# Pacing of the row gathers on the Pool queue, and the order of spread and query matmuls on TensorE, in both edge layers

A Trainium2 kernel in raw Bass, reviewed for correctness before it was run.

## The reference

~~~python
import numpy as np
import jax
import jax.numpy as jnp
def _softmax(x, axis=-1):
    return jax.nn.softmax(x, axis=axis)
def _gelu(x):
    return jax.nn.gelu(x, approximate=True)
def _silu(x):
    return jax.nn.silu(x)
def _sigmoid(x):
    return jax.nn.sigmoid(x)
def _layernorm(x, axis=-1, eps=1e-05):
    m = jnp.mean(x, axis=axis, keepdims=True)
    v = jnp.var(x, axis=axis, keepdims=True)
    return (x - m) / jnp.sqrt(v + eps)
def _scatter_add(tgt, idx, src, axis=0):
    return tgt.at[idx].add(src)
def _segment_sum(src, seg, n):
    return jax.ops.segment_sum(src, seg, n)
kernel_name = 'mk_gnn_preln_d2_gnn_r16_19786e'
def setup_inputs(seed: int=0):
    np.random.seed(seed)
    _w = jnp.asarray
    def _rec_inputs():
        import jax
        import jax.numpy as jnp
        _gk = jax.random.key(seed)
        x = -0.0001978 + 0.9998 * jax.random.normal(jax.random.fold_in(_gk, 1), (6250, 128), jnp.float32)
        _s = jax.random.randint(jax.random.fold_in(_gk, 2), (100000,), 0, 6250, jnp.int32)
        _d = jax.random.randint(jax.random.fold_in(_gk, 3), (100000,), 0, 6250, jnp.int32)
        _loop = jnp.arange(6250, dtype=jnp.int32)
        src = jnp.concatenate([_s, _d, _loop])
        dst = jnp.concatenate([_d, _s, _loop])
        _o = jnp.argsort(dst, stable=True)
        src = src[_o]
        dst = dst[_o]
        return (x, src, dst)
    x, src, dst = _rec_inputs()
    def _L0_gnn_setup():
        import jax, jax.numpy as jnp
        import numpy as np
        N_NODES = 3125
        N_EDGES = 50000
        D_MODEL = 128
        N_HEAD = 8
        key = jax.random.key(seed)
        k_e, k_x, k_q, k_k, k_v = jax.random.split(key, 5)
        bound = float(np.sqrt(6.0 / (D_MODEL + D_MODEL)))
        return {'edge_index': jax.random.randint(k_e, (2, N_EDGES), 0, N_NODES, dtype=jnp.int64), 'embeds': jax.random.normal(k_x, (N_NODES, D_MODEL), dtype=jnp.float32), 'Wq': jax.random.uniform(k_q, (D_MODEL, D_MODEL), jnp.float32, -bound, bound), 'Wk': jax.random.uniform(k_k, (D_MODEL, D_MODEL), jnp.float32, -bound, bound), 'Wv': jax.random.uniform(k_v, (D_MODEL, D_MODEL), jnp.float32, -bound, bound), 'gamma': jnp.ones((D_MODEL,), jnp.float32), 'beta': jnp.zeros((D_MODEL,), jnp.float32), 'n_head': N_HEAD}
    _L0_gnn_all = _L0_gnn_setup()
    _L0_gnn_in = {k: v for k, v in _L0_gnn_all.items() if k in ('Wq', 'Wk', 'Wv', 'gamma', 'beta')}
    del _L0_gnn_all
    def _L1_gnn_setup():
        import jax, jax.numpy as jnp
        import numpy as np
        N_NODES = 2500
        N_EDGES = 40000
        D_FEAT = 128
        key = jax.random.key(seed)
        k1, k2, k3, k4 = jax.random.split(key, 4)
        x = jax.random.normal(k1, (N_NODES, D_FEAT), dtype=jnp.float32)
        beta = jax.random.uniform(k2, (1,), dtype=jnp.float32)
        row = jax.random.randint(k3, (N_EDGES,), 0, N_NODES)
        col = (row + 1 + jax.random.randint(k4, (N_EDGES,), 0, N_NODES - 1)) % N_NODES
        edge_index = jnp.stack([row, col]).astype(jnp.int64)
        return {'x': x, 'beta': beta, 'edge_index': edge_index}
    _L1_gnn_all = _L1_gnn_setup()
    _L1_gnn_in = {k: v for k, v in _L1_gnn_all.items() if k in ('beta',)}
    del _L1_gnn_all
    return {'x': x, 'src': src, 'dst': dst, 'L0_gnn_Wq': _L0_gnn_in['Wq'], 'L0_gnn_Wk': _L0_gnn_in['Wk'], 'L0_gnn_Wv': _L0_gnn_in['Wv'], 'L0_gnn_gamma': _L0_gnn_in['gamma'], 'L0_gnn_beta': _L0_gnn_in['beta'], 'L1_gnn_beta': _L1_gnn_in['beta']}
def reference(x, src, dst, L0_gnn_Wq, L0_gnn_Wk, L0_gnn_Wv, L0_gnn_gamma, L0_gnn_beta, L1_gnn_beta):
    import jax
    import jax.numpy as jnp
    def _L0_gnn_ref(edge_index, embeds, Wq, Wk, Wv, gamma, beta, n_head):
        import jax, jax.numpy as jnp
        import numpy as np
        N_NODES = 3125
        N_EDGES = 50000
        D_MODEL = 128
        N_HEAD = 8
        rows, cols = (edge_index[0], edge_index[1])
        nvar, d_model = embeds.shape
        evar = rows.shape[0]
        hd = d_model // n_head
        rowE = embeds[rows]
        colE = embeds[cols]
        qE = (rowE @ Wq).reshape(evar, n_head, hd)
        kE = (colE @ Wk).reshape(evar, n_head, hd)
        vE = (colE @ Wv).reshape(evar, n_head, hd)
        att = jnp.einsum('ehd,ehd->eh', qE, kE)
        att = jnp.clip(att, -10.0, 10.0)
        expAtt = jnp.exp(att)
        attNorm = jax.ops.segment_sum(expAtt, rows, num_segments=nvar)[rows]
        att = expAtt / (attNorm + 1e-08)
        resE = (att[..., None] * vE).reshape(evar, d_model)
        res = jax.ops.segment_sum(resE, rows, num_segments=nvar)
        res = res + embeds
        mean = jnp.mean(res, axis=-1, keepdims=True)
        var = jnp.mean(jnp.square(res - mean), axis=-1, keepdims=True)
        res = (res - mean) * jax.lax.rsqrt(var + 1e-06) * gamma + beta
        return res
    def _L1_gnn_ref(x, beta, edge_index):
        import jax, jax.numpy as jnp
        import numpy as np
        N_NODES = 2500
        N_EDGES = 40000
        D_FEAT = 128
        num_nodes = x.shape[0]
        row, col = (edge_index[0], edge_index[1])
        loop = jnp.arange(num_nodes, dtype=row.dtype)
        row = jnp.concatenate([row, loop])
        col = jnp.concatenate([col, loop])
        norm = jnp.linalg.norm(x, axis=1)
        alpha = jnp.sum(x[row] * x[col], axis=1) / (norm[row] * norm[col])
        alpha = alpha * beta[0]
        amax = jax.ops.segment_max(alpha, row, num_segments=num_nodes)
        alpha = jnp.exp(alpha - amax[row])
        denom = jax.ops.segment_sum(alpha, row, num_segments=num_nodes)
        alpha = alpha / denom[row]
        out = jax.ops.segment_sum(alpha[:, None] * x[col], row, num_segments=num_nodes)
        return out
    edge_index = jnp.stack([src, dst])
    h = jnp.maximum(_layernorm(x, axis=-1), 0.0)
    x = x + _L0_gnn_ref(edge_index, h, L0_gnn_Wq, L0_gnn_Wk, L0_gnn_Wv, L0_gnn_gamma, L0_gnn_beta, 8)
    h = jnp.maximum(_layernorm(x, axis=-1), 0.0)
    x = x + _L1_gnn_ref(h, L1_gnn_beta, edge_index)
    return x
_drawn_inputs = setup_inputs
def setup_inputs(seed=0):
    import zlib
    import numpy as np
    out = dict(_drawn_inputs(seed))
    spreads = {'L0_gnn_gamma': (1.0, 0.2), 'L0_gnn_beta': (0.0, 0.1)}
    factors = {}
    for name, (base, spread) in spreads.items():
        noise = np.random.default_rng([zlib.crc32(name.encode()), seed]).standard_normal(out[name].shape)
        drawn = base * np.exp(spread * noise) if base else spread * noise
        out[name] = jnp.asarray(drawn.astype(out[name].dtype))
    for name, factor in factors.items():
        out[name] = (out[name] * factor).astype(out[name].dtype)
    return out
~~~

## The kernel before

This version passed the check below.

Parts that the change does not touch are left out, as marked.

~~~python
import concourse.bass as bass
from concourse import mybir
from contextlib import ExitStack
P = 128
N = 6250
D = 128
HEADS = 8
HD = D // HEADS
E = 206250
NBLK = (N + P - 1) // P
NPAD = NBLK * P
NBUK = NBLK + 1
TAIL = N - (NBLK - 1) * P
LASTB = NBLK - 1
STEP = 10
CHUNK = 90
SPC = CHUNK // STEP
SIGN_AT, STAGE_AT, ROWS_AT, ADDR_AT, HOT_AT, ROWI_AT = 1, 3, 5, 7, 3, 8
WHOLE_AT = (1,)
MULTIPLIED = CHUNK // STEP - len(WHOLE_AT)
TURN_AT, PROJECT_AT, MEANS_AT, SQUARES_AT = (0, 4), (2, 6), (5, 6, 7), 9
LEAD, PEEL = 2, 2
QT = 2
CSTORE = 3
NCHUNK = 18
COLS = NCHUNK * CHUNK
LASTROW = E - (P - 1) * COLS
PAD_SRC = P * NBLK
BATCH = 10
BATCHES = CHUNK // BATCH
BRING = 3
GT = 4
GE = GT * P
ROW = 16
OWN = 1 << (P * CHUNK + NBUK * (ROW - 1) + ROW * P - 1).bit_length()
CG = (P * CHUNK + NBUK * (ROW - 1) + ROW * P - 1) // (ROW * P)
UPG = 2
UW = GE // UPG
UNITS = (E + NBLK * (ROW - 1 + UW - 1)) // UW
GROUPS = -(-UNITS // UPG)
UNITS = UPG * GROUPS
TPU = GT // UPG
NT = GT * GROUPS
WORDS = NT * P
ROOM = CG * P * ROW
PACK = 256
RING0 = 8
NEAR = 4
SLABS = -(-NT // P)
WHOLE = NT // P
REST = NT - WHOLE * P
LOADS = ((0, 4), (4, 8), (8, SLABS))
FILL_STEP = (N - SLABS * P) // (P - 1)
RING1 = 12
SOON = 4
IDS0, IDS1 = 8, 4
TRIO = 3
FOUR = 4
PART = 7
PARTS = NBLK // PART
EARLY = 4
AW0 = D + HEADS
AW1 = D + 1
TW = D + 2
f32 = mybir.dt.float32
bf16 = mybir.dt.bfloat16
i32 = mybir.dt.int32
ALU = mybir.AluOpType
ACT = mybir.ActivationFunctionType
AX_X = mybir.AxisListType.X
ds = bass.ds
def need(eng, semaphore, value):
    if isinstance(value, int) and value <= 0:
        return
    eng.wait_ge(semaphore, value)
class Chain:
    def __init__(self, eng, semaphore):
        self.eng, self.semaphore, self.count = eng, semaphore, 0
    def __call__(self, instruction):
        self.count += 1
        instruction.then_inc(self.semaphore, 1)
        self.eng.wait_ge(self.semaphore, self.count)
def over(ap, n):
    return ap.unsqueeze(2).broadcast_to((ap.shape[0], ap.shape[1], n))
def under(ap, n):
    return ap.unsqueeze(1).broadcast_to((ap.shape[0], n, ap.shape[1]))
def sort_and_project(nc, mem, dram, ins):
    src, dst, x, wq, wk, wv, gamma, beta, cos_beta = ins
    with ExitStack() as ctx:
        def sb(name, shape, dt=f32):
            return ctx.enter_context(nc.sbuf_tensor(name, shape, dt))
        def sem(name):
            return ctx.enter_context(nc.semaphore(name))
        iota, ident, x_sb, q_sb = mem["iota"], mem["ident"], mem["x"], mem["q"]
        h_sb = mem["h"][:, 0:NBLK * D].rearrange("p (t f) -> p t f", f=D)
        slots, loc_f, blkid, gb_sb, cb_sb = mem["slots"], mem["loc"], mem["blkid"], mem["gb"], mem["cb"]
        PS = mem["psum"]
        ends = sb("ends", [P, 2 * COLS], i32)
        src_i, dst_i = ends[:, 0:COLS], ends[:, COLS:2 * COLS]
# ... lines 100 to 143 left out
        edges = sb("edges", [NBUK, NCHUNK])
        rows = sb("rows", [NBUK, NCHUNK])
        before = sb("before", [NBUK, NCHUNK])
        first = sb("first", [NBUK, NCHUNK])
# ... lines 148 to 196 left out
        s_offd = sem("s_offd")
        s_row = [sem("s_row0"), sem("s_row1")]
        s_rank = sem("s_rank")
        s_ranked = sem("s_ranked")
# ... lines 201 to 236 left out
        def after(t, r, n):
            t, r = (t + (r + n) // 2 if r + n >= 2 else t), (r + n) % 2
            return None if isinstance(t, int) and t >= NCHUNK // 2 else (t, r)
        def tiles_of(t, r, half):
            if isinstance(t, int) and not 1 <= t < NCHUNK // 2 - 1:
                return None
            s = 2 * r + half
# ... lines 244 to 252 left out
        def _(sp):
# ... lines 254 to 275 left out
            for r in range(2):
                sp.dma_start(offrow[:, r:r + 1, :], dram["offs"][:, r:r + 1, :]).then_inc(s_row[r], 16)
            def stores(t, r):
                for half in range(2):
# ... lines 280 to 291 left out
            def loads(t, r):
                if not (isinstance(t, int) and t == NCHUNK // 2 - 1):
                    sp.wait_ge(s_rank, SPC * (2 * t + r) + 1)
                    sp.dma_start(offrow[:, r:r + 1, :], dram["offs"][:, ds(2 * t + r + 2, 1), :]).then_inc(s_row[r], 16)
                stores(t, r)
            every_chunk(sp, loads)
# ... lines 298 to 302 left out
        @block.gpsimd
        def _(pool):
            nc.gpsimd.iota(bucket_no, [[1, NBUK], [0, CHUNK]], base=0, channel_multiplier=0,
                           allow_small_or_imprecise_dtypes=True).then_inc(s_const, 1)
# ... lines 307 to 316 left out
            nc.gpsimd.iota(rho[:, :], [[P * ROW, CG]], base=0, channel_multiplier=ROW,
                           allow_small_or_imprecise_dtypes=True).then_inc(s_const, 1)
            pool.wait_ge(s_pool, 5)
            nc.gpsimd.affine_select(out=tri[:, :], in_=tri[:, :], compare_op=ALU.is_gt, fill=0.0,
                                    base=0, pattern=[[1, P]], channel_multiplier=-1).then_inc(s_const, 1)
# ... lines 322 to 327 left out
            nc.gpsimd.affine_select(out=bidiag[:, :], in_=bidiag[:, :], compare_op=ALU.not_equal, fill=1.0,
                                    base=0, pattern=[[-1, P]], channel_multiplier=1).then_inc(s_pool, 1)
            pool.wait_ge(s_pool, 6)
            nc.gpsimd.affine_select(out=bidiag[:, :], in_=bidiag[:, :], compare_op=ALU.not_equal, fill=-1.0,
                                    base=1, pattern=[[-1, P]], channel_multiplier=1).then_inc(s_pool, 1)
            pool.wait_ge(s_pool, 7)
            nc.gpsimd.affine_select(out=bidiag[:, :], in_=bidiag[:, :], compare_op=ALU.not_equal, fill=1.0,
                                    base=-NBLK, pattern=[[N, P]], channel_multiplier=1).then_inc(s_const, 1)
            nc.gpsimd.iota(filler, [[PACK, SLABS * P]], base=0, channel_multiplier=FILL_STEP * PACK,
                           allow_small_or_imprecise_dtypes=True).then_inc(s_filler, 1)
            pool.wait_ge(s_filled, 32)
            nc.gpsimd.iota(row_no, [[1, CG * P]], base=0, channel_multiplier=0,
                           allow_small_or_imprecise_dtypes=True).then_inc(s_const, 1)
            def scatters(t, r):
                pool.wait_ge(s_addr, 2 * t + r + 1)
                pool.wait_ge(s_stage, 2 * t + r + 1)
                need(pool, s_scat[1 - r], 16 * CG * (t + r))
                pool.sem_inc(s_go, 1)
                for g in range(CG):
                    pool.indirect_dma_start(
                        out=words_of, out_offset=bass.IndirectOffsetOnAxis(ap=addr[:, r, g:g + 1], axis=0),
                        in_=stage[:, r, g * ROW:(g + 1) * ROW], in_offset=None).then_inc(s_scat[r], 16)
            for r in range(2):
                scatters(0, r)
            with pool.Fori(1, NCHUNK // 2) as t:
                for r in range(2):
                    scatters(t, r)
            for r in range(2):
                pool.wait_ge(s_scat[r], 16 * CG * (NCHUNK // 2))
        @block.tensor
        def _(pe):
# ... lines 359 to 369 left out
            nc.tensor.matmul(base_ps, tri[0:NBUK, 0:NBUK], bk[:, 1:2], start=True, stop=True)
            nc.tensor.matmul(first_ps, tri[0:NBUK, 0:NBUK], rows[:, :], start=True, stop=True).then_inc(s_base, 1)
            pe.wait_ge(s_delta, 1)
            nc.tensor.matmul(step_ps, bidiag[0:NBUK, 0:NBUK], delta[:, :], start=True, stop=True).then_inc(s_step, 1)
# ... lines 374 to 379 left out
            def rank(t, r, m):
                ch = 2 * t + r
                need(pe, s_ranked, SPC * ch + m)
                if m == 0:
                    pe.wait_ge(s_hot, NCHUNK + ch + 1)
                    pe.wait_ge(s_row[r], 16 * t + 16)
                    nc.tensor.matmul(rank_ps, ones_2[:, :], offrow[:, r, :], start=True, stop=False)
                else:
# ... lines 388 to 451 left out
        def _(act):
# ... lines 453 to 485 left out
            def chunk(t, r):
                ch, following = 2 * t + r, after(t, r, 1)
                act.wait_ge(s_pknow, ch + 1)
                for b in range(BATCHES):
                    k, q = b % BRING, BATCHES * ch + b
                    for half in range(2):
                        tiles = tiles_of(t, r, half)
                        if tiles and b == TURN_AT[half]:
# ... lines 494 to 501 left out
                            last.then_inc(s_hnow, 1)
                    if b not in WHOLE_AT:
                        act.wait_ge(s_equal, q + 1)
                        for c in range(BATCH):
# ... lines 506 to 508 left out
                    if b == STAGE_AT and r == 1:
                        stage_rows(t, 0)
                    elif b == STAGE_AT and not (isinstance(t, int) and t == 0):
                        stage_rows(t - 1, 1)
                    if following and b == SIGN_AT:
# ... lines 514 to 534 left out
        def _(dve):
# ... lines 536 to 577 left out
            link(ts(n_i[:, 1, :], n_i[:, 0, :], ROW.bit_length() - 1, None, lsr))
            nc.vector.tensor_copy(rows[:, :], n_i[:, 1, :]).then_inc(s_gcount, 1)
            dve.wait_ge(s_gcount, 1)
            link(nc.vector.reduce_sum(bk[:, 0:1], edges[:, :], AX_X))
# ... lines 582 to 693 left out
            tt(x_sb[:, :, :], x_sb[:, :, :], under(gb_sb[:, 1, :], NBLK), ALU.add).then_inc(s_shifted, 1)
            dve.wait_ge(s_shifted, 1)
def walk(eng, step, ring, first=-2, drain=4, peel=1):
    whole = (GROUPS - ring) // ring
    for i in range(first, peel * ring):
        step(i, i % ring, i // ring)
    with eng.Fori(peel, whole) as t:
        for u in range(ring):
            step(ring * t + u, u, t)
    for i in range(ring * whole, GROUPS + drain):
        step(i, i % ring, i // ring)
def inside(g):
    return not isinstance(g, int) or 0 <= g < GROUPS
class BlockNumbers:
    def __init__(self, nc, eng, blkid, ring, span, ahead):
        self.nc, self.eng, self.blkid = nc, eng, blkid
        self.ring, self.span, self.ahead = ring, span, ahead
        self.turn, self.part, self.first, self.held = None, None, None, ()
    def __call__(self, i, u, t, h):
        part = u // self.span
        if self.turn is not t or self.part != part:
            a = self.ring * t + self.span * part + self.ahead
            n = self.span
            if isinstance(t, int):
                b = min(a + n, GROUPS)
                a = max(a, 0)
                n = b - a
            _, self.held = self.nc.values_load_multi_w_load_instructions(
                self.blkid[0:1, ds(UPG * a, UPG * n)], engines=[self.eng.engine], min_val=0, max_val=LASTB,
                skip_runtime_bounds_check_because="counted from the sorted units")
            self.turn, self.part, self.first = t, part, a
        k = i + self.ahead - self.first if isinstance(t, int) else u % self.span
        return self.held[UPG * k + h]
def words_in(dram, a, b):
    return dram["sorted"][a * P * P:b * P * P].rearrange("(k q c) -> q k c", q=P, c=P)
def last_words(dram):
    return dram["sorted"][WHOLE * P * P:WORDS].rearrange("(q c) -> q c", c=P)
def gather_groups(pool, ring, table, G, idx, s_idx, s_read, s_gat, s_go):
    def step(i, u, t):
        if not inside(i):
            return
        pool.wait_ge(s_idx, i + 1)
        need(pool, s_read, i - ring + 1)
        pool.sem_inc(s_go, 1)
        for j in range(GT):
            pool.indirect_dma_start(out=G[:, u, j, :], out_offset=None, in_=table,
                                    in_offset=bass.IndirectOffsetOnAxis(ap=idx[:, u, j:j + 1], axis=0)
                                    ).then_inc(s_gat[u], 16)
    walk(pool, step, ring, first=0, drain=0)
def rows_of_groups(sp, ring, rows, s_spread, s_row, dram):
    parts = ring // FOUR
    def load(t, h, n=FOUR):
        sp.dma_start(rows[0:n, h, :], dram["loc_rows"][ds(ring * t + FOUR * h, n), :]).then_inc(s_row[h], 16)
    for h in range(parts):
        load(0, h)
    with sp.Fori(1, GROUPS // ring) as t:
        for h in range(parts):
            sp.wait_ge(s_spread, ring * (t - 1) + FOUR * (h + 1))
            load(t, h)
    t = GROUPS // ring
    for h in range(parts):
        n = min(FOUR, GROUPS - ring * t - FOUR * h)
        if n > 0:
            sp.wait_ge(s_spread, ring * (t - 1) + FOUR * (h + 1))
            load(t, h, n)
def spread_row(pe, nc, ring, g_u, g_t, out, pick_row, rows, s_row, s_spread):
    h = g_u // FOUR
    pe.wait_ge(s_row[h], 16 * (g_t + 1))
    nc.tensor.matmul(out, pick_row[:, g_u % FOUR, :], rows[:, h, :], start=True, stop=True).then_inc(s_spread, 1)
def layer0_edges(nc, mem, dram):
    with ExitStack() as ctx:
        def sb(name, shape, dt=f32):
            return ctx.enter_context(nc.sbuf_tensor(name, shape, dt))
        def sem(name):
            return ctx.enter_context(nc.semaphore(name))
        iota, ident, q_sb = mem["iota"], mem["ident"], mem["q"]
        slots, loc_f, blkid, acc = mem["slots"], mem["loc"], mem["blkid"], mem["acc"]
        acc = acc[:, 0:NBLK * AW0]
        part_no = mem["part_no"]
        PS = mem["psum"]
        G = sb("kv_rows", [P, RING0, GT, 2 * D])
        idx = sb("idx_ring", [P, RING0, GT], i32)
        hot = sb("hot0", [P, NEAR, GE])
        hotT = sb("hotT0", [P, NEAR, GE])
        rows = sb("rows0", [FOUR, RING0 // FOUR, GE], bf16)
        pick_row = mem["pick_row"]
        by_tile = sb("by_tile", [P, SLABS, P], bf16)
        prod = sb("prod0", [P, GE])
# ... lines 782 to 784 left out
        Q_ps = [PS[:, 512 * k:512 * k + GE] for k in range(NEAR)]
        B_ps = [PS[:, 512 * k:512 * k + GE] for k in (4, 5)]
        S_ps = [PS[:, 512 * k:512 * k + UPG * AW0].rearrange("p (h f) -> p h f", h=UPG) for k in (6, 7)]
        tile_ps = PS[:, 0:SLABS * P].rearrange("p (k e) -> p k e", e=P)
# ... lines 789 to 795 left out
        s_idx = sem("s_idx0")
        s_gat = [sem(f"s_gat0_{k}") for k in range(RING0)]
        s_go = sem("s_go0")
        s_part = sem("s_part0")
        s_turned = sem("s_turned0")
        s_bytile = sem("s_bytile0")
        s_stored = sem("s_stored0")
        s_row = [sem(f"s_row0_{k}") for k in range(RING0 // FOUR)]
        s_pick = sem("s_pick")
        s_spread = sem("s_spread0")
        s_hot = sem("s_hot0")
        s_hotT = sem("s_hotT0")
        s_q = sem("s_q0")
        s_prod = sem("s_prod0")
# ... lines 810 to 819 left out
        def _(sp):
# ... lines 821 to 827 left out
            sp.wait_ge(s_stored, 32)
            rows_of_groups(sp, RING0, rows, s_spread, s_row, dram)
        @block.gpsimd
        def _(pool):
            nc.gpsimd.iota(part_no[:, :], [[0, 1]], base=0, channel_multiplier=1,
                           allow_small_or_imprecise_dtypes=True).then_inc(s_part, 1)
            gather_groups(pool, RING0, dram["kv"], G, idx, s_idx, s_vx, s_gat, s_go)
        @block.scalar
        def _(act):
            def indices(g, u):
                if inside(g):
                    nc.scalar.copy(idx[:, u, :], slots[:, ds(GT * g, GT)]).then_inc(s_idx, 1)
            act.wait_ge(s_decoded, 1)
            for g in range(RING0):
                indices(g, g)
            act.wait_ge(s_turned, 1)
            nc.scalar.activation(by_tile[:, 0:whole, :], tile_ps[:, 0:whole, :], ACT.Copy).then_inc(s_bytile, 1)
            nc.scalar.activation(by_tile[0:rest, whole, :], tile_ps[0:rest, whole, :], ACT.Copy).then_inc(s_bytile, 1)
            def step(i, u, t):
                if inside(i):
                    v = u % NEAR
                    act.wait_ge(s_clip, i + 1)
                    need(act, s_sum, i + 1 - NEAR)
                    nc.scalar.activation(vx[:, v, :, D:AW0], clip[:, v, :].rearrange("p (j h) -> p j h", h=HEADS),
                                         ACT.Exp).then_inc(s_ex, 1)
                    indices(i + RING0, u)
            walk(act, step, RING0, first=0, drain=0)
        @block.tensor
        def _(pe):
            for n, (a, b) in enumerate(LOADS):
                pe.wait_ge(s_words[n], 32 if b == SLABS else 16)
                for k in range(a, b):
                    w = min(P, NT - k * P)
                    last = nc.tensor.transpose(word_ps[:, k, 0:w], words[0:w, k, :], ident[0:w, 0:w])
                last.then_inc(s_across, 1)
            pe.wait_ge(s_decoded, len(LOADS))
            for k in range(SLABS):
                w = min(P, NT - k * P)
                last = nc.tensor.transpose(tile_ps[0:w, k, :], loc_f[:, k * P:k * P + w], ident[:, :])
            last.then_inc(s_turned, 1)
            pe.wait_ge(s_bytile, 2)
            pe.wait_ge(s_pick, 1)
            block_3_on = BlockNumbers(nc, pe, blkid, RING0, IDS0, 3)
            def step(i, u, t):
                if inside(i + 5):
                    need(pe, s_hotT, i + 4)
                    spread_row(pe, nc, RING0, (u + 5) % RING0, t + (u + 5) // RING0, B_ps[(u + 5) % 2],
                               pick_row, rows, s_row, s_spread)
                if inside(i + 3):
                    k = (u + 3) % NEAR
                    blks = [block_3_on(i, u, t, h) for h in range(UPG)]
                    pe.wait_ge(s_hotT, i + 4)
                    need(pe, s_prod, i + 4 - NEAR)
                    for j in range(GT):
                        last = nc.tensor.matmul(Q_ps[k][:, j * P:(j + 1) * P], hotT[:, k, j * P:(j + 1) * P],
                                                q_sb[:, ds(blks[j // TPU], 1), :].rearrange("p o f -> p (o f)"),
                                                start=True, stop=True)
                    last.then_inc(s_q, 1)
                if inside(i - 3):
                    k = (u - 3) % NEAR
                    pe.wait_ge(s_vx, i - 2)
                    pe.wait_ge(s_hot, i - 2)
                    need(pe, s_acc, UPG * (i - 4))
                    for j in range(GT):
                        last = nc.tensor.matmul(S_ps[(u - 3) % 2][:, j // TPU, :], hot[:, k, j * P:(j + 1) * P],
                                                vx[:, k, j, :], start=(j % TPU == 0), stop=(j % TPU == TPU - 1))
                    last.then_inc(s_sum, 1)
            walk(pe, step, RING0, first=-5, drain=3)
        @block.vector
        def _(dve):
            nc.vector.tensor_copy(pick_row[:, :, :], over(ident[0:FOUR, 0:FOUR], P)).then_inc(s_pick, 1)
            link = Chain(dve, s_v)
            flat_ps = word_ps.rearrange("p k e -> p (k e)")
            for n, (a, b) in enumerate(LOADS):
                a, b = a * P, min(b * P, NT)
                dve.wait_ge(s_across, n + 1)
                link(nc.vector.tensor_copy(slots[:, a:b], flat_ps[:, a:b]))
                link(nc.vector.tensor_scalar(loc_f[:, a:b].bitcast(i32), slots[:, a:b], PACK - 1, None, ALU.bitwise_and))
                link(nc.vector.tensor_scalar(loc_f[:, a:b], loc_f[:, a:b].bitcast(i32), -1.0, None, ALU.add))
                nc.vector.tensor_scalar(slots[:, a:b], slots[:, a:b], PACK.bit_length() - 1, None,
                                        ALU.logical_shift_right).then_inc(s_decoded, 1)
            nc.vector.memset(acc[:, :], 0.0).then_inc(s_zero, 1)
            dve.wait_ge(s_zero, 1)
            dve.wait_ge(s_part, 1)
            block_4_back = BlockNumbers(nc, dve, blkid, RING0, IDS0, -4)
            def add_unit(i, u, t, h):
                g = i - 4
                blk = block_4_back(i, u, t, h)
                if h == 0:
                    dve.wait_ge(s_sum, g + 1)
                need(dve, s_acc, UPG * g + h)
                sums = acc[:, ds(blk * AW0, AW0)]
                nc.vector.tensor_tensor(sums, sums, S_ps[u % 2][:, h, :], ALU.add).then_inc(s_acc, 1)
            def step(i, u, t):
                if inside(i + 4):
                    k = u % NEAR
                    dve.wait_ge(s_spread, i + 5)
                    need(dve, s_q, i + 5 - NEAR)
                    nc.vector.tensor_scalar(hotT[:, k, :], B_ps[u % 2], part_no[:, 0:1], None,
                                            ALU.is_equal).then_inc(s_hotT, 1)
                if inside(i):
                    dve.wait_ge(s_gat[u], 16 * GT * (t + 1))
                    dve.wait_ge(s_q, i + 1)
                    need(dve, s_red, i)
# ... lines 932 to 934 left out
                if inside(i - 2):
# ... lines 936 to 939 left out
                    nc.vector.tensor_tensor(v[:, :, 0:D].rearrange("p j (h d) -> p j h d", d=HD),
                                            G[:, (u - 2) % RING0, :, D:2 * D].rearrange("p j (h d) -> p j h d", d=HD),
                                            v[:, :, D:AW0].unsqueeze(3).broadcast_to((P, GT, HEADS, HD)),
                                            ALU.mult).then_inc(s_vx, 1)
# ... lines 944 to 959 left out
                if inside(i - 4):
                    add_unit(i, u, t, 1)
            walk(dve, step, RING0, first=-4, drain=4)
def between_layers(nc, mem, dram):
    with ExitStack() as ctx:
        def sb(name, shape, dt=f32):
            return ctx.enter_context(nc.sbuf_tensor(name, shape, dt))
        def sem(name):
            return ctx.enter_context(nc.semaphore(name))
# ... lines 969 to 994 left out
        def _(sp):
            rows = dram["h1"].rearrange("(t p) f -> p t f", p=P)
            for n, (a, b) in enumerate(halves):
                sp.wait_ge(s_tab, n + 1)
                sp.dma_start(rows[:, a:b, :], table[:, a:b, :]).then_inc(s_h1, 16)
            sp.wait_ge(s_h1, 32)
        @block.scalar
# ... lines 1002 to 1092 left out
def layer1_edges(nc, mem, dram):
    with ExitStack() as ctx:
        def sb(name, shape, dt=f32):
            return ctx.enter_context(nc.sbuf_tensor(name, shape, dt))
        def sem(name):
            return ctx.enter_context(nc.semaphore(name))
# ... lines 1099 to 1103 left out
        PS = mem["psum"]
        G = sb("h_rows", [P, RING1, GT, TW])
        idx = sb("idx_ring1", [P, RING1, GT], i32)
        loc_b = sb("loc_b", [P, NT], bf16)
        iota_j = sb("iota_j", [P, P, GT], bf16)
        rows = sb("rows1", [FOUR, RING1 // FOUR, GE], bf16)
        pick_row = mem["pick_row"]
        hot = sb("hot1", [P, RING1, P, GT], bf16)
        prod = sb("prod1", [P, GE])
# ... lines 1113 to 1123 left out
        Q_ps = [PS[:, 512 * k:512 * k + GE] for k in (0, 1)]
        B_ps = [PS[:, 512 * k:512 * k + GE] for k in (2, 3)]
        L_ps = [PS[:, 512 * k:512 * k + GE] for k in (4, 5)]
        S_ps = [PS[:, 512 * k:512 * k + UPG * AW1].rearrange("p (h f) -> p h f", h=UPG) for k in (6, 7)]
        E_ps = [PS[:, 512 * k + 384:512 * k + 384 + GT] for k in (6, 7)]
        s_idx = sem("s_idx1")
        s_gat = [sem(f"s_gat1_{k}") for k in range(RING1)]
        s_go = sem("s_go1")
        s_row = [sem(f"s_row1_{k}") for k in range(RING1 // FOUR)]
        s_spread = sem("s_spread1")
        s_locb = sem("s_locb")
        s_hot = sem("s_hot1")
        s_hotT = sem("s_hotT1")
        s_q = sem("s_q1")
        s_prod = sem("s_prod1")
# ... lines 1139 to 1154 left out
        def _(sp):
            rows_of_groups(sp, RING1, rows, s_spread, s_row, dram)
        @block.gpsimd
        def _(pool):
            gather_groups(pool, RING1, dram["h1"], G, idx, s_idx, s_sum, s_gat, s_go)
        @block.scalar
        def _(act):
            def indices(g, u):
                if inside(g):
                    nc.scalar.copy(idx[:, u, :], slots[:, ds(GT * g, GT)]).then_inc(s_idx, 1)
            for g in range(RING1):
                indices(g, g)
            def scaled(out, u, scale):
                for j in range(GT):
                    last = nc.scalar.activation(out[:, j * P:(j + 1) * P], hot[:, u, :, j],
                                                ACT.Copy, scale=scale[:, j:j + 1])
                return last
            def step(i, u, t):
                if inside(i):
                    act.wait_ge(s_prod, i + 1)
                    need(act, s_below, i + 1 - RING1)
                    nc.scalar.activation(logit[:, u, :], cosb[:, u % SOON, :], ACT.Identity,
                                         bias=cb[:, 1:2]).then_inc(s_logit, 1)
                    indices(i + RING1, u)
                if inside(i - 7):
                    k = (u - 7) % SOON
                    act.wait_ge(s_below, i - 6)
                    nc.scalar.activation(wgt[:, k, :], below[:, k, :], ACT.Exp).then_inc(s_wgt, 1)
                if inside(i - 1):
                    act.wait_ge(s_logit, i)
                    act.wait_ge(s_hot, i)
                    need(act, s_L, i - TRIO)
                    scaled(hotl[:, (u - 1) % TRIO, :], (u - 1) % RING1,
                           logit[:, (u - 1) % RING1, :]).then_inc(s_hotl, 1)
                if inside(i - 7):
                    act.wait_ge(s_wgt, i - 6)
                    need(act, s_sum, i - 6 - TRIO)
                    scaled(hotw[:, (u - 7) % TRIO, :], (u - 7) % RING1, wgt[:, k, :]).then_inc(s_hotw, 1)
                if inside(i - 5):
                    act.wait_ge(s_fall, UPG * (i - 4))
                    nc.scalar.activation(corr[:, (u - 5) % RING1, :], fall[:, (u - 5) % SOON, :],
                                         ACT.Exp).then_inc(s_corr, 1)
            walk(act, step, RING1, first=0, drain=7)
        @block.tensor
        def _(pe):
            block_1_on = BlockNumbers(nc, pe, blkid, RING1, IDS1, 1)
            def step(i, u, t):
                if inside(i + 4):
                    need(pe, s_hotT, i + 3)
                    spread_row(pe, nc, RING1, (u + 4) % RING1, t + (u + 4) // RING1, B_ps[u % 2],
                               pick_row, rows, s_row, s_spread)
                if inside(i + 1):
                    k = (u + 1) % 2
                    blks = [block_1_on(i, u, t, h) for h in range(UPG)]
                    pe.wait_ge(s_hotT, i + 2)
                    need(pe, s_prod, i)
                    for j in range(GT):
                        last = nc.tensor.matmul(Q_ps[k][:, j * P:(j + 1) * P],
                                                hotT[:, (u + 1) % RING1, j * P:(j + 1) * P],
                                                q_sb[:, ds(blks[j // TPU], 1), :].rearrange("p o f -> p (o f)"),
                                                start=True, stop=True)
                    last.then_inc(s_q, 1)
                if inside(i - 2):
                    pe.wait_ge(s_hotl, i - 1)
                    need(pe, s_gmax, i - 3)
                    for j in range(GT):
                        last = nc.tensor.transpose(L_ps[u % 2][:, j * P:(j + 1) * P],
                                                   hotl[:, (u - 2) % TRIO, j * P:(j + 1) * P], ident[:, :])
                    last.then_inc(s_L, 1)
                if inside(i - 5):
                    n = (u - 5) % RING1
                    pe.wait_ge(s_newtop, UPG * (i - 4))
                    need(pe, s_below, i - 6)
                    need(pe, s_acc, UPG * (i - 9))
                    for j in range(GT):
                        last = nc.tensor.matmul(E_ps[u % 2][:, j:j + 1], hotT[:, n, j * P:(j + 1) * P],
                                                newtop[:, n, j // TPU:j // TPU + 1], start=True, stop=True)
                    last.then_inc(s_E, 1)
                if inside(i - 8):
                    pe.wait_ge(s_hotw, i - 7)
                    need(pe, s_below, min(i - 6, GROUPS) if isinstance(i, int) else i - 6)
                    need(pe, s_acc, UPG * (i - 9))
                    for j in range(GT):
                        last = nc.tensor.matmul(S_ps[u % 2][:, j // TPU, :], hotw[:, (u - 8) % TRIO, j * P:(j + 1) * P],
                                                G[:, (u - 8) % RING1, j, 0:AW1],
                                                start=(j % TPU == 0), stop=(j % TPU == TPU - 1))
                    last.then_inc(s_sum, 1)
            walk(pe, step, RING1, first=-4, drain=8)
        @block.vector
        def _(dve):
            nc.vector.tensor_copy(loc_b[:, :], loc_f[:, :]).then_inc(s_locb, 1)
            nc.vector.tensor_copy(iota_j[:, :, :], over(iota[:, :], GT)).then_inc(s_locb, 1)
            dve.wait_ge(s_locb, 2)
            block_4_back = BlockNumbers(nc, dve, blkid, RING1, IDS1, -4)
            block_10_back = BlockNumbers(nc, dve, blkid, RING1, IDS1, -10)
            def add_unit(i, u, t, h):
                g = i - 10
                blk = block_10_back(i, u, t, h)
                if h == 0:
                    dve.wait_ge(s_sum, g + 1)
                    dve.wait_ge(s_corr, g + 1)
                need(dve, s_acc, UPG * g + h)
                sums = acc[:, ds(blk * AW1, AW1)]
                nc.vector.scalar_tensor_tensor(sums, sums, corr[:, (u - 10) % RING1, h:h + 1], S_ps[u % 2][:, h, :],
                                               ALU.mult, ALU.add).then_inc(s_acc, 1)
            def cosines(u, a, b):
# ... lines 1261 to 1266 left out
            def step(i, u, t):
# ... lines 1268 to 1299 left out
                if inside(i):
                    dve.wait_ge(s_gat[u], 16 * GT * (t + 1))
                    dve.wait_ge(s_q, i + 1)
                    need(dve, s_logit, i + 1 - SOON)
# ... lines 1304 to 1317 left out
                if inside(i + 3):
                    dve.wait_ge(s_spread, i + 4)
                    need(dve, s_E, i + 4 - RING1)
                    nc.vector.tensor_scalar(hotT[:, (u + 3) % RING1, :], B_ps[(u + 3) % 2], part_no[:, 0:1], None,
                                            ALU.is_equal).then_inc(s_hotT, 1)
                if inside(i - 4):
                    raised(1)
# ... lines 1325 to 1327 left out
def finish(nc, mem, out):
    with ExitStack() as ctx:
        den = ctx.enter_context(nc.sbuf_tensor("den", [P, NBLK], f32))
        s_v = ctx.enter_context(nc.semaphore("s_v2"))
        s_res = ctx.enter_context(nc.semaphore("s_res"))
        s_out = ctx.enter_context(nc.semaphore("s_out"))
# ... lines 1334 to 1354 left out
_INS = ["x", "src", "dst", "L0_gnn_Wq", "L0_gnn_Wk", "L0_gnn_Wv", "L0_gnn_gamma", "L0_gnn_beta", "L1_gnn_beta"]
def program(nc, x, src, dst, wq, wk, wv, gamma, beta, cos_beta, out):
    dram = {
        "sorted": nc.dram_tensor("sorted_edges", (WORDS + NCHUNK * ROOM,), f32).ap(),
        "counts": nc.dram_tensor("column_counts", (NCHUNK, NBUK * STEP), f32).ap(),
        "offs": nc.dram_tensor("column_offsets", (2, NCHUNK, NBUK * STEP), bf16).ap(),
        "loc_rows": nc.dram_tensor("loc_rows", (GROUPS, GE), bf16).ap(),
        "kv": nc.dram_tensor("kv_table", (NPAD, 2 * D), f32).ap(),
        "h1": nc.dram_tensor("h1_table", (NPAD, TW), f32).ap(),
    }
    with ExitStack() as ctx:
        def sb(name, shape, dt=f32):
            return ctx.enter_context(nc.sbuf_tensor(name, shape, dt))
        mem = {
# ... lines 1369 to 1379 left out
            "top": sb("top", [P, NBLK]),
            "pick_row": sb("pick_row", [FOUR, FOUR, P], bf16),
            "psum": ctx.enter_context(nc.psum_tensor("psum", [P, 4096], f32)),
        }
# ... lines 1384 to 1390 left out
def kernel(**inputs):
# ... lines 1392 to 1396 left out
    for name in _INS:
        a = np.ascontiguousarray(inputs[name])
        arrays[f"in_{name}"] = a
        args.append(nc.dram_tensor(f"in_{name}", a.shape, mybir.dt.from_np(a.dtype), kind="ExternalInput").ap())
    args.append(nc.dram_tensor("out_0", (N, D), f32, kind="ExternalOutput").ap())
# ... lines 1402 to 1404 left out
~~~

## The change

The gather loop shared by the two edge layers is paced: a group's four indirect DMAs are issued only once `LANDED` = 2 DMAs' worth of the previous group's completions has arrived, so fewer gathers queue up at a time. In both layers TensorE now issues the query matmuls of a group before it spreads the row of a later group. In layer 1 VectorE needs the query product sooner, so it should wait less. No data layout or arithmetic changes.

~~~diff
--- before.py
+++ after.py
@@ -52,8 +52,9 @@
 LOADS = ((0, 4), (4, 8), (8, SLABS))
 FILL_STEP = (N - SLABS * P) // (P - 1)
 RING1 = 12
 SOON = 4
+LANDED = 2
 IDS0, IDS1 = 8, 4
 TRIO = 3
 FOUR = 4
 PART = 7
@@ -733,8 +734,10 @@
         if not inside(i):
             return
         pool.wait_ge(s_idx, i + 1)
         need(pool, s_read, i - ring + 1)
+        if not isinstance(i, int) or i > 0:
+            pool.wait_ge(s_gat[(u - 1) % ring], 16 * GT * (t + (u - 1) // ring) + 16 * LANDED)
         pool.sem_inc(s_go, 1)
         for j in range(GT):
             pool.indirect_dma_start(out=G[:, u, j, :], out_offset=None, in_=table,
                                     in_offset=bass.IndirectOffsetOnAxis(ap=idx[:, u, j:j + 1], axis=0)
@@ -868,12 +871,8 @@
             pe.wait_ge(s_bytile, 2)
             pe.wait_ge(s_pick, 1)
             block_3_on = BlockNumbers(nc, pe, blkid, RING0, IDS0, 3)
             def step(i, u, t):
-                if inside(i + 5):
-                    need(pe, s_hotT, i + 4)
-                    spread_row(pe, nc, RING0, (u + 5) % RING0, t + (u + 5) // RING0, B_ps[(u + 5) % 2],
-                               pick_row, rows, s_row, s_spread)
                 if inside(i + 3):
                     k = (u + 3) % NEAR
                     blks = [block_3_on(i, u, t, h) for h in range(UPG)]
                     pe.wait_ge(s_hotT, i + 4)
@@ -882,8 +881,12 @@
                         last = nc.tensor.matmul(Q_ps[k][:, j * P:(j + 1) * P], hotT[:, k, j * P:(j + 1) * P],
                                                 q_sb[:, ds(blks[j // TPU], 1), :].rearrange("p o f -> p (o f)"),
                                                 start=True, stop=True)
                     last.then_inc(s_q, 1)
+                if inside(i + 5):
+                    need(pe, s_hotT, i + 4)
+                    spread_row(pe, nc, RING0, (u + 5) % RING0, t + (u + 5) // RING0, B_ps[(u + 5) % 2],
+                               pick_row, rows, s_row, s_spread)
                 if inside(i - 3):
                     k = (u - 3) % NEAR
                     pe.wait_ge(s_vx, i - 2)
                     pe.wait_ge(s_hot, i - 2)
@@ -1198,12 +1201,8 @@
         @block.tensor
         def _(pe):
             block_1_on = BlockNumbers(nc, pe, blkid, RING1, IDS1, 1)
             def step(i, u, t):
-                if inside(i + 4):
-                    need(pe, s_hotT, i + 3)
-                    spread_row(pe, nc, RING1, (u + 4) % RING1, t + (u + 4) // RING1, B_ps[u % 2],
-                               pick_row, rows, s_row, s_spread)
                 if inside(i + 1):
                     k = (u + 1) % 2
                     blks = [block_1_on(i, u, t, h) for h in range(UPG)]
                     pe.wait_ge(s_hotT, i + 2)
@@ -1213,8 +1212,12 @@
                                                 hotT[:, (u + 1) % RING1, j * P:(j + 1) * P],
                                                 q_sb[:, ds(blks[j // TPU], 1), :].rearrange("p o f -> p (o f)"),
                                                 start=True, stop=True)
                     last.then_inc(s_q, 1)
+                if inside(i + 4):
+                    need(pe, s_hotT, i + 3)
+                    spread_row(pe, nc, RING1, (u + 4) % RING1, t + (u + 4) // RING1, B_ps[u % 2],
+                               pick_row, rows, s_row, s_spread)
                 if inside(i - 2):
                     pe.wait_ge(s_hotl, i - 1)
                     need(pe, s_gmax, i - 3)
                     for j in range(GT):
~~~

## The check

The check is the build for the chip, then a run in the instruction-level simulator with its race detector on. The run must end, and the outputs must be finite and agree with the reference within bounds. The ways it can end:

A. it passes
B. a data race: two accesses to the same memory (SBUF, PSUM or DRAM) that nothing orders, a PSUM bank conflict among them
C. a semaphore race: a wait that different increments can meet, or an increment or clear that is not ordered with a wait and can change what the wait sees
D. deadlock or hang: instructions wait on each other for ever, whether the build finds the cycle, the simulator stops, or the run times out
E. NaN or inf turns up in an output or on the way
F. wrong values: finite, but they differ from the reference by more than the check allows
G. a read of memory that was never written or still holds another tile's data, or an access out of bounds
H. the build refuses the kernel: no space, an operand or instruction that the hardware rules do not allow, or a check of the builder such as low-precision accumulation
I. the chip stops the program with an error

## The review, before the run

**1. The new Pool wait (greatest risk).** `pool.wait_ge(s_gat[(u - 1) % ring], 16 * GT * (t + (u - 1) // ring) + 16 * LANDED)`.

The target is right. For u=3 it is slot 2 at 64t+32. For u=0 it is slot ring-1 at 64(t-1)+32, which is group i-1. Group 0 is skipped by `i > 0`. All earlier trips of that slot had finished: the slot's DMAs are issued only after `need(pool, s_read, i - ring + 1)`, which lies behind VectorE's `dve.wait_ge(s_gat[u], 16 * GT * (t + 1))`. So the base 64t is exact.

The extra 32 is not exact. Group i-1 issued four indirect DMAs back to back, each with `.then_inc(s_gat[u], 16)`, and no wait stands between them. Any two of the four can bring the count to 64t+32. So can partial counts from three or four of them, since the 16 increments of a DMA come from engines that finish independently. The Trainium skill's DMA page says that DMAs in flight on one queue are not ordered by it, and that a threshold below the full sum over a shared semaphore does not say which transfer landed.

The old waits on this semaphore asked for all 64, which only one set of increments can meet. The other visible DMA semaphores follow the same habit:
- `s_words[n]` has one semaphore per load, with 32 where two DMAs share it.
- `s_h1` and `s_stored` are waited on at 32.
- `s_scat` is waited on at the full `16 * CG`.
- `s_row` has one semaphore per part of the ring.

The new wait is the first visible one at a value inside a set of concurrent increments. It guards no data, so values would not change. A detector that demands a determined set of increments behind each wait has reason to reject it, as early as group 1 of layer 0 (32 of 64 on `s_gat[0]`).

**2. Hang through the new wait.** Group i-1's DMAs are already issued and wait on nothing afterwards. The count reaches 64t+64 unaided. Safe.

**3. G and idx reuse.** `s_idx` and `s_read` are still waited on before the DMAs. The consumer still waits for the full 64. Safe.

**4. Layer 0 matmul order.** Q(i+3) needs `s_hotT` ≥ i+4 and `s_prod` ≥ i, both from VectorE step i-1. Spread(i+5) needs `s_hotT` ≥ i+4. VectorE step i needs spread(i+4), which is in PE step i-1, now behind Q(i+2). That Q needs hotT(i+2) and prod(i-2), both from VectorE step i-2. Every edge goes to an earlier step, so there is no cycle.

Prologue: steps -5 and -4 do spread(0) and spread(1). Step -3 does Q(0) after hotT(0), then spread(2). It runs.

**5. Layer 1 matmul order.** PE step i-1 does Q(i), needing hotT(i) from VectorE step i-3 and prod(i-2) from step i-2. It then does spread(i+3), needing hotT(i+1) from step i-2. VectorE step i then uses both. Prologue step -1 does Q(0) and then spread(3), needing from VectorE only hotT(0) and hotT(1). No cycle.

**6. PSUM and rows.** `B_ps` alternates by group parity. The overwrite still waits for the hotT that read the bank, and VectorE still waits on `s_spread` by name. Query and spread banks are disjoint: 0-3 against 4-5 in layer 0, 0-1 against 2-3 in layer 1. `rows` is reloaded only after `s_spread`. No visible reader used `s_q` as a stand-in for a spread.

**7. Block-number registers.** `block_3_on` and `block_1_on` are called in the same steps with the same arguments. Safe.

**8. Numerics, shapes, build.** Operands and accumulation flags are unchanged. The wait expression has the same affine form as waits already built, such as `ring * (t - 1) + FOUR * (h + 1)`. Safe.

The least trusted place is the `16 * LANDED` term. The remaining doubt is whether the simulator takes DMAs of one Pool queue as completing in order, in which case the version passes.

Chances: A 0.25, B 0.03, C 0.66, D 0.03, E 0.00, F 0.01, G 0.00, H 0.02, I 0.00

Forecast: C

## The result

The version failed with a semaphore race.

~~~text
SemaphoreRace: Pool (I-4242) waits for semaphore $173 s_gat0_0 >= 32, which can be met by Pool (I-4230) (incremented it to 16), Pool (I-4233) (incremented it to 32) and also by Pool (I-4236) (incremented it to 48), Pool (I-4239) (incremented it to 64): on hardware the wait may pass after either.
~~~

## The repair

A later version passed the same check. Against the failing version:

~~~diff
--- before.py
+++ after.py
@@ -729,22 +729,22 @@
     return dram["sorted"][a * P * P:b * P * P].rearrange("(k q c) -> q k c", q=P, c=P)
 def last_words(dram):
     return dram["sorted"][WHOLE * P * P:WORDS].rearrange("(q c) -> q c", c=P)
 def gather_groups(pool, ring, table, G, idx, s_idx, s_read, s_gat, s_go):
     def step(i, u, t):
         if not inside(i):
             return
         pool.wait_ge(s_idx, i + 1)
         need(pool, s_read, i - ring + 1)
-        if not isinstance(i, int) or i > 0:
-            pool.wait_ge(s_gat[(u - 1) % ring], 16 * GT * (t + (u - 1) // ring) + 16 * LANDED)
         pool.sem_inc(s_go, 1)
         for j in range(GT):
+            if j == LANDED and (not isinstance(i, int) or i > 0):
+                pool.wait_ge(s_gat[(u - 1) % ring], 16 * GT * (t + (u - 1) // ring + 1))
             pool.indirect_dma_start(out=G[:, u, j, :], out_offset=None, in_=table,
                                     in_offset=bass.IndirectOffsetOnAxis(ap=idx[:, u, j:j + 1], axis=0)
                                     ).then_inc(s_gat[u], 16)
     walk(pool, step, ring, first=0, drain=0)
 def rows_of_groups(sp, ring, rows, s_spread, s_row, dram):
     parts = ring // FOUR
     def load(t, h, n=FOUR):
         sp.dma_start(rows[0:n, h, :], dram["loc_rows"][ds(ring * t + FOUR * h, n), :]).then_inc(s_row[h], 16)
     for h in range(parts):
~~~

## Why

**The fault.** The change added one wait in `gather_groups`, ahead of a group's DMAs:

`pool.wait_ge(s_gat[(u - 1) % ring], 16 * GT * (t + (u - 1) // ring) + 16 * LANDED)`

Layer 0 walks with `first=0` and a ring of eight. Group 0 (i=0, u=0, t=0) skips the wait because of `i > 0`. It issues four indirect DMAs, each with `.then_inc(s_gat[u], 16)` on slot 0. Nothing waits between them.

Group 1 (i=1, u=1, t=0) then waits on `s_gat[0]` for 64 × 0 + 32 = 32. The tool names this wait: `s_gat0_0 >= 32`. The next wait of this line on slot 0 comes at i=9 and asks for 96, so the message belongs to group 1.

**Why 32 is not a definite event.** Four increments of 16 are outstanding, and they sum to 64. In issue order they lead to 16, 32, 48 and 64, the figures printed for I-4230, I-4233, I-4236 and I-4239. Nothing makes the first two complete first. The last two, or another mix, can supply the 32. The tool states this: "on hardware the wait may pass after either". That no data hangs on the wait does not matter to the check.

By the code, the same fault stands in every later group, since each threshold lies 32 into a set of 64, and in layer 1, which calls the same function. No run shows a second message.

**The repair.** It removes the wait at the half count. The new wait stands inside the loop, at `if j == LANDED`, and asks for `16 * GT * (t + (u - 1) // ring + 1)`. For group 1 that is 64. Only all four DMAs of group 0 together can bring the semaphore there, so the set of increments behind the wait is fixed. It cannot hang on itself, because those four were issued in the previous step.

This is a cure, not a silencing. The wait still paces the gathers: two DMAs of a group go out early, and the other two go out once the previous group has landed whole. At most four plus two DMAs are then unfinished. The failing form did not give so firm a bound, since a group two back could still hold 32 of its 64 outstanding.

**What has no part in it.** Moving `spread_row` behind the query matmuls on TensorE, in both layers, is absent from the repair's diff. It therefore stays in the passing version, so that order is acceptable to the check. The constant `LANDED = 2` also stays, now as a position in the loop rather than a count of completions. `pool.sem_inc(s_go, 1)` now precedes the pacing wait. That follows from moving the wait and does not remove the race.

**Not settled.** The failing version's output values, had the checker let it continue, were not run. Whether either form of pacing gains any time was not run.

## On a chip

The wait would be just as indefinite on a chip: the Trainium skill's page "DMA: Bandwidth & Descriptors" says that the engines behind a DMA finish independently, and that two DMAs in flight on one semaphore can fill each other's count. By the code it would probably harm only the pacing, because VectorE still waits for the full `16 * GT * (t + 1)` before it reads `G`, and the new wait guards no buffer. No run on a chip is shown.

## The review in hindsight

The review forecast C and named the cause. The deciding step was to set the threshold against the set of increments in flight: "Any two of the four can bring the count to 64t+32." It also placed the first failure where the tool found it: "as early as group 1 of layer 0 (32 of 64 on `s_gat[0]`)".

Comparing the new wait with the kernel's other visible DMA waits, which by the review's reading ask for full sums, helped to show that the new one was of a different kind. The review also separated the question of harm ("It guards no data") from the question of whether the check would object.

The doubt it left open, whether the simulator takes DMAs of one Pool queue as completing in order, is settled by the message as far as the race check goes: the printed counts rise in issue order, but the check does not rely on that order. Its clearing of the two TensorE reorderings is borne out, since they remain in the version that passed. No real flaw shows.

## What to carry to other kernels

When a change adds a wait on a semaphore that several DMAs in flight share, write down all the increments that can be outstanding while the wait is pending, and their sum. Where nothing waits between those DMAs, only the full sum names a definite event; a threshold inside the set can be met by different DMAs, and here the race check rejected it although the wait only paced and guarded no data. To throttle at part of a group, wait for the whole earlier group at a later place in the issue loop, as the repair does.
